# A change to a kernel

A Trainium2 kernel in raw Bass. Each change is traced through the code before it is run; then its result is given, and at the end why.

## The inputs

From the reference program:

~~~python
kernel_name = 'mk_recurrent_d1_jaxref_r4_74a9dc'
~~~

The reference program's inputs, by name, type and shape:

~~~text
L0_attn_x: float32 [8, 512, 256]
L0_attn_Wq: float32 [256, 256]
L0_attn_bq: float32 [256]
L0_attn_Wdown: float32 [256, 64]
L0_attn_bdown: float32 [64]
L0_attn_Wup: float32 [64, 512]
L0_attn_bup: float32 [512]
L0_attn_Wout: float32 [256, 256]
L0_attn_bout: float32 [256]
L0_ffn_W_qkv: float32 [256, 768]
L0_ffn_b_qkv: float32 [768]
L0_ffn_W_gate: float32 [256, 8]
L0_ffn_b_gate: float32 [8]
L0_ffn_W_experts: float32 [8, 256, 256]
L0_ffn_b_experts: float32 [8, 256]
~~~

## The kernel

This version passes the check below. Parts that the changes do not touch are left out, as marked.

~~~python
from contextlib import ExitStack
import concourse.bass as bass
from concourse import mybir
ALU = mybir.AluOpType
ACT = mybir.ActivationFunctionType
AX = mybir.AxisListType.X
F32 = mybir.dt.float32
F32R = mybir.dt.float32r
BF16 = mybir.dt.bfloat16
U32 = mybir.dt.uint32
P = 128
EPS = 1e-5
SLOTS = 16
GROUP = 4
# ... lines 15 to 19 left out
def wait(engine, semaphore, count):
    if not isinstance(count, int) or count > 0:
        engine.wait_ge(semaphore, count)
def wait_apart(engine, passed, semaphore, count):
    wait(engine, semaphore, count)
    if not isinstance(count, int):
        engine.sem_inc(passed, 1)
def front_bank_users(s, prev, body, nxt):
    early = late = None
    if s % 4 == 0 and body:
        early = "bias"
    if s % 4 == 1 and (prev if s == 1 else body):
        early = "attn"
    if s % 4 == 2 and (nxt if s == 14 else body):
        early = "max"
    if nxt:
        if s == 15:
            early = "latent"
# ... lines 38 to 40 left out
def build(nc, x, Wq, bq, Wdown, bdown, Wup, bup, Wout, bout, W_qkv, b_qkv, W_gate, b_gate, W_experts, b_experts, out):
    B, T, D = x.shape
    E = W_gate.shape[1]
    L = Wdown.shape[1]
    H = 16
    DH = D // H
    TILES = T // P
    CH = D // P
    HC = H // CH
    assert (TILES, CH, H, E, 2 * L, GROUP) == (4, 2, 16, 8, P, 4) and B % 2 == 0
    ROWS = PRODUCTS * DH + 3
    SCALE = float(DH) ** -0.5
    HALF = H * H * DH // 2
    STACKED = 16 * STACK_DMAS
# ... lines 55 to 61 stand in the diff
        def bank(name, shape):
            return ctx.enter_context(nc.psum_tensor(name, shape, F32))
        def sem(name):
            return ctx.enter_context(nc.semaphore(name))
        w_hi = sb("w_hi", [P, CH, NW], F32R)
# ... lines 67 to 73 stand in the diff
        eb_stage = scratch[0:4 * E, CH * NW + 2 * D:CH * NW + 3 * D]
        eb_low = scratch[0:4 * E, CH * NW + 3 * D:CH * NW + 4 * D].bitcast(F32R)
        probs = scratch[:, 0:4096].rearrange("p (s i q) -> p s i q", s=2, i=GROUP)
        prod = scratch[:, 4096:8192].rearrange("p (s n) -> p s n", s=2)
        assert CH * NW + 4 * D <= 8192
        ident = sb("ident", [P, P])
        iota = sb("iota", [P, TILES, E])
# ... lines 81 to 91 stand in the diff
        vareps = sb("vareps", [P, TILES])
        rstd = sb("rstd", [P, TILES])
        xT_hi = sb("xT_hi", [P, 2, CH, T], F32R)
        xT_lo = sb("xT_lo", [P, 2, CH, T], F32R)
        parts = sb("parts", [P, 2, 3, T], BF16)
        rest = sb("rest", [P, T])
        q_stack = sb("q_stack", [ROWS, H, T], BF16)
        k_stack = sb("k_stack", [ROWS, H, T], BF16)
        v_one = sb("v_one", [P, 2, TILES, H, DH + 1])
        logits = sb("logits", [P, TILES, E])
        gsum = sb("gsum", [P, TILES])
        gshift = sb("gshift", [P, TILES, E])
        gate = sb("gate", [P, TILES, E])
        top = sb("top", [P, TILES, 8])
        topi = sb("topi", [P, TILES, 8], U32)
        topf = sb("topf", [P, TILES, 2])
        pick = sb("pick", [P, 2, TILES, E])
# ... lines 109 to 115 stand in the diff
        mparts = sb("mparts", [16, 2, 3, P], BF16)
        av = sb("av", [P, T])
        arec = sb("arec", [P, TILES, GROUP])
        attn = sb("attn", [P, TILES, D])
        scaled = sb("scaled", [P, 2, D])
        z = sb("z", [P, 2, TILES, D])
        mq = sb("mq", [P, D])
        mkv = sb("mkv", [P, 2, 2, D])
        msc = sb("msc", [P, 2, H, H])
        mmax = sb("mmax", [P, H])
        msum = sb("msum", [P, H])
        mrec = sb("mrec", [P, 2, H])
        mo = sb("mo", [P, D])
        moT_hi = sb("moT_hi", [P, CH, P], F32R)
# ... lines 130 to 135 stand in the diff
        p_moe = bank("p_moe", [P, 2, D])
        p_mla = bank("p_mla", [P, 2 * D])
        p_front = bank("p_front", [P, T])
        names = """st_done max_scores_done av_done moe_done mq_done mkv_done moT_done wo_done xT_done qk_done v_done latent_done
            gateT_done bias_done maxT_done attnT_done
            exp_done part1_done part2_done xhi_done lat_hi_done gexp_done cT_done z_begun mexp_done mohi_done m1_done
            av_out tanh_done scaled_done whi_done
# ... lines 143 to 151 stand in the diff
        mrows = [sem("mrows0"), sem("mrows1")]
        xfin_loaded = [sem("xfin_loaded0"), sem("xfin_loaded1")]
        stored = [sem("stored0"), sem("stored1")]
# ... lines 155 to 157 left out
        def weight_views(w, start, width):
            if start != QK:
                return [(w[:, :, start:start + width], stage[:, :, start:start + width])]
            return [(w[:, c, QK:QK + width].rearrange("p (k d h) -> p k d h", d=DH, h=HC),
                     stage[:, c, QK:QK + width].rearrange("p (k h d) -> p k d h", d=DH, h=HC)) for c in range(CH)]
        def up_views(to, src):
# ... lines 164 to 169 stand in the diff
            for s in range(SLOTS):
                slot(0, s, 0, False, True, True)
            with engine.Fori(0, (B - 2) // 2) as i:
                for par in (1, 0):
                    for s in range(SLOTS):
# ... lines 175 to 181 stand in the diff
            return there, 16 * b + s + 6, ((s + 6) // 4) % 4, (s + 2) % 4
        @block.sync
        def _(sp):
            def sp_wait(semaphore, count):
                wait_apart(sp, S["sp_passed"], semaphore, count)
            def load_weights():
                sp.dma_start(x_in[:], x_v[0]).then_inc(S["x_loaded"], 16)
                for n, (start, width) in enumerate(pieces):
                    to = stage[:, :, start:start + width]
# ... lines 191 to 200 left out
                    else:
                        e = (start - EX) // D
                        srcs = [(to[:, :, 0:D], W_experts[e]), (to[:, :, D:2 * D], W_experts[e + 1])]
                    for dst, src in srcs:
                        sp.dma_start(dst, src.rearrange("(c p) n -> p c n", p=P)).then_inc(w_loaded[n], 16)
                    if start == QK:
                        for i in range(4):
                            src = b_qkv[(i % 2) * D + (i // 2) * P:][0:P].rearrange("(h d) -> d h", h=HC)
# ... lines 209 to 218 stand in the diff
                    sp.dma_start(eb_stage[E * r:E * r + E, :], b_experts).then_inc(w_loaded[-1], 16)
            def stack(c, b):
                sp_wait(S["part3_done"], 4 * b + 2 * c + 2)
                sp_wait(S["st_done"], 64 * b - (32 if c == 0 else 0))
                heads = slice(HC * c, HC * c + HC)
                for r in range(PRODUCTS):
                    for to, which, part in ((q_stack, 0, Q_PARTS[r]), (k_stack, 1, K_PARTS[r])):
                        sp.dma_start(to[DH * r:DH * r + DH, heads, :], parts[:, which, part, :]).then_inc(stacked[c], 16)
            def slot(b, s, par, prev, body, nxt):
                if s == 0 and body and nxt:
                    sp_wait(S["xT_done"], 4 * (b + 1))
                    sp.dma_start(x_in[:], x_v[b + 1]).then_inc(S["x_loaded"], 16)
                if s == 0 and body:
# ... lines 232 to 239 stand in the diff
                    g = (s // 4 + 1) % 4
                    n = 4 * b + s // 4 + 1
                    sp_wait(S["m3_done"], n + 1)
# ... lines 243 to 255 stand in the diff
        @block.tensor
        def _(pe):
            def front_bank_free(b, s, late, prev, body, nxt):
                at, name = s, front_bank_users(s, prev, body, nxt)[0] if late else None
                while at > 0 and not name:
                    at -= 1
                    name = next((user for user in reversed(front_bank_users(at, prev, body, nxt)) if user), None)
                if not name:
                    if isinstance(b, int) and b == -1:
                        return
                    if isinstance(b, int) and b == B:
                        pe.wait_ge(S["attn_out"], TILES * B - 1)
                    else:
                        pe.wait_ge(S["cT_done"], b + 1)
                    return
                t = at // 4
                semaphore, count = {
                    "attn": ("attn_out", 4 * b + t),
                    "bias": ("z_begun", 4 * b + t + 1),
                    "max": ("mrest_done", 4 * b + t + 2),
                    "xT": ("xlo_done", 4 * (b + 1) + at - 1),
                    "qk": ("rest_done", 4 * (b + 1) + QK_SLOT.get(at, 0) + 1),
                    "v": ("logits_out", 4 * (b + 1) + at - 8),
                    "latent": ("lat_lo_done", b + 2),
# ... lines 280 to 291 stand in the diff
            def x_tile(par, t):
                return lambda c: (xT_hi[:, par, c, P * t:P * t + P], xT_lo[:, par, c, P * t:P * t + P])
            def x_row(par):
                return lambda c: (xT_hi[:, par, c, :], xT_lo[:, par, c, :])
# ... lines 296 to 306 left out
            def front(b, s, par, name):
                b1, par1 = b + 1, 1 - par
                if name == "attn":
                    wait(pe, S["av_out"], 4 * b + s // 4)
                    for qt in range(TILES):
                        last = pe.transpose(p_front[:, P * qt:P * qt + P], av[:, P * qt:P * qt + P], ident[:])
                    last.then_inc(S["attnT_done"], 1)
                if name == "bias":
# ... lines 315 to 321 stand in the diff
                    pe.transpose(p_front[0:16, 0:P], negmax[:, g % 2, :], ident[:]).then_inc(S["maxT_done"], 1)
                if name == "xT":
                    t = s - 2
                    wait(pe, S["xn_done"], 4 * b1 + t + 1)
                    for c in range(CH):
                        last = pe.transpose(p_front[:, P * c:P * c + P], x_in[:, t, P * c:P * c + P], ident[:])
                    last.then_inc(S["xT_done"], 1)
                if name == "qk":
                    i = QK_SLOT[s]
                    start = QK + (i % 2) * D + (i // 2) * P
                    if i == 0:
                        wait(pe, S["xlo_done"], 4 * b1 + 4)
# ... lines 334 to 340 stand in the diff
                    wait(pe, S["cparts_done"], 2 * (b1 + 1))
                    for t in range(TILES):
                        last = pe.transpose(p_front[0:4 * E, P * t:P * t + P],
                                            c_parts[:, t, :, :].rearrange("p r e -> p (r e)"), ident[:])
                    last.then_inc(S["gateT_done"], 1)
            def mla_early(b, t, j, body):
                tile = 4 * b + t
                if j == 1:
                    wait(pe, S["mo_out"], tile - 1)
                    wait(pe, S["mkv_out"], tile + 1 if body else TILES * B)
                    for c in range(CH):
                        last = pe.transpose(p_mla[:, P * c:P * c + P], mo[:, P * c:P * c + P], ident[:])
                    last.then_inc(S["moT_done"], 1)
# ... lines 354 to 360 stand in the diff
                if s == 1:
                    wait(pe, S["v_out"], 4 * b + 4)
                if j == 0:
                    wait(pe, S["av_out"], 4 * b + t)
                for i in range(GROUP):
                    last = pe.matmul(p_av[32 * i:32 * i + DH + 1, :], v_one[:, par, j, GROUP * t + i, :],
                                     probs[:, (s - 1) % 2, i, :], start=(j == 0), stop=(j == 3))
                last.then_inc(S["av_done"], 1)
            def slot(b, s, par, prev, body, nxt):
# ... lines 370 to 373 left out
                early, late = front_bank_users(s, prev, body, nxt)
                if there and mi == 0 and mg in (0, 2):
                    wait(pe, stacked[mg // 2], STACKED * (b + 1 + (1 if mg == 0 else 0)))
                if body:
                    if j == 0:
                        wait(pe, mrows[t % 2], 48 * (2 * b + t // 2 + 1))
                    if s == 0 and isinstance(b, int) and b == 0:
                        pe.wait_ge(S["wlo_done"], len(pieces) + 1)
                    scores_t(b, t, j, s, 0)
                    scores_t(b, t, j, s, 1)
# ... lines 384 to 396 stand in the diff
                if j == 0 and body:
                    wait(pe, S["mq_out"], tile + 1)
# ... lines 399 to 405 stand in the diff
                if body:
                    wait(pe, S["scaled_done"], 2 * n)
                    split_matmul(p_moe[:].rearrange("p e f -> p (e f)"), x_tile(par, t), weights(EX + 512 * j, 512), "moe_done")
                if late:
                    front_bank_free(b, s, True, prev, body, nxt)
# ... lines 411 to 420 stand in the diff
            batches(pe, slot)
        @block.scalar
        def _(act):
            def exponentials(b, s, par, i):
                n = 64 * b + 4 * s + i
                wait(act, S["st_done"], n + 1)
                if i == 0:
                    wait(act, S["av_done"], 16 * b + s - 1)
                act.activation(probs[:, s % 2, i, :], p2[i % 2][:, :], ACT.Exp, scale=SCALE).then_inc(S["exp_done"], 1)
            def front(b, s, par, name):
                b1, par1 = b + 1, 1 - par
                if name == "bias":
                    t = s // 4
                    wait(act, S["bias_done"], 4 * b + t + 1)
                    if s == 0:
                        wait(act, S["g_done"], 4 * (b - 1))
                    act.activation(z[:, par, t, :], p_front[:, 0:D], ACT.Copy).then_inc(S["z_begun"], 1)
                if name == "max":
                    g = (s // 4 + 1) % 4
                    n = 4 * b + s // 4 + 1
                    wait(act, S["maxT_done"], n + 1)
                    wait(act, mrows[g % 2], 48 * (2 * b + (s // 4 + 1) // 2))
                    act.activation(mparts[:, g % 2, 0, :], p_front[0:16, 0:P], ACT.Copy).then_inc(S["m1_done"], 1)
                if name == "xT":
                    t = s - 2
                    wait(act, S["xT_done"], 4 * b1 + t + 1)
                    if t == 0:
                        wait(act, S["moe_done"], 16 * b)
                        wait(act, S["mq_done"], 4 * b)
                    act.activation(xT_hi[:, par1, :, P * t:P * t + P], p_front[:, 0:D].rearrange("p (c n) -> p c n", c=CH),
                                   ACT.Copy).then_inc(S["xhi_done"], 1)
                if name == "qk":
                    i = QK_SLOT[s]
                    n = 4 * b1 + i
                    wait(act, S["qk_done"], n + 1)
                    if i >= 2:
                        wait(act, stacked[0], STACKED * (b1 + 1))
# ... lines 458 to 470 stand in the diff
                tile = 4 * b + t
                early, late = front_bank_users(s, prev, body, nxt)
                if body:
                    exponentials(b, s, par, 0)
                    exponentials(b, s, par, 1)
                if nxt and s - 1 in QK_SLOT:
                    i = QK_SLOT[s - 1]
                    wait(act, S["rest_done"], 4 * (b + 1) + i + 1)
                    act.activation(parts[:, i % 2, 1, :], rest[:], ACT.Copy).then_inc(S["part2_done"], 1)
                if j == 1 and (prev if t <= 1 else body):
# ... lines 481 to 486 stand in the diff
                    act.activation(av[:], p_av[:, :], ACT.Copy).then_inc(S["av_out"], 1)
                if early:
                    front(b, s, par, early)
# ... lines 490 to 495 stand in the diff
                        wait(act, S["moe_added" if k else "moe_one"], n)
                        act.activation(scaled[:, k, :], p_moe[:, k, :], ACT.Copy,
                                       scale=combine[:, par, t, e:e + 1]).then_inc(S["scaled_done"], 1)
                if late:
                    front(b, s, par, late)
                if j == 3 and body:
                    wait(act, S["mshift_done"], tile + 1)
                    act.activation(msc[:, t % 2], msc[:, t % 2], ACT.Exp, scale=SCALE).then_inc(S["mexp_done"], 1)
                if s == 13 and nxt:
                    wait(act, S["gshift_done"], b + 2)
                    act.activation(gate[:], gshift[:], ACT.Exp).then_inc(S["gexp_done"], 1)
                if prev and 4 <= s <= 7:
                    f = s - 4
# ... lines 509 to 514 stand in the diff
                for to, src in weight_views(w_hi, start, width):
                    last = act.activation(to, src, ACT.Copy)
                last.then_inc(S["whi_done"], 1)
            act.wait_ge(w_loaded[-2], 32)
            for to, src in up_views(up_hi[:], up_stage):
# ... lines 520 to 530 stand in the diff
            def row_max(u, mg, mi, qt):
                wait(dve, S["max_scores_done"], 4 * u + qt + 1)
                if mi == 0 and qt == 0:
# ... lines 534 to 539 left out
            def sum_scores(tile, m, lo):
                wait(dve, S["score_products"], 2 * tile + lo + 1)
                if lo == 0:
                    wait(dve, S["value_products"], 2 * tile - 2)
# ... lines 544 to 546 left out
                wait(dve, S["value_products"], 2 * tile + lo + 1)
# ... lines 548 to 551 left out
            def front(b, s, par, name):
                b1, par1 = b + 1, 1 - par
# ... lines 554 to 566 left out
                if name == "max":
# ... lines 568 to 575 left out
                    dve.tensor_tensor(mparts[:, g % 2, 2, :], mrest[:], mparts[:, g % 2, 1, :], ALU.subtract).then_inc(S["m3_done"], 1)
                if name == "xT":
# ... lines 578 to 580 left out
                    dve.tensor_tensor(xT_lo[at], p_front[:, 0:D].rearrange("p (c n) -> p c n", c=CH), xT_hi[at].bitcast(F32),
                                      ALU.subtract).then_inc(S["xlo_done"], 1)
                if name == "qk":
                    i = QK_SLOT[s]
                    n = 4 * b1 + i
                    wait(dve, S["part1_done"], n + 1)
# ... lines 587 to 601 stand in the diff
                                             in1=latent[L:P, :].bitcast(F32), op0=ALU.add, op1=ALU.subtract).then_inc(S["lat_lo_done"], 1)
            def gate_softmax(b1):
                wait(dve, S["logits_out"], 4 * b1 + 4)
                dve.tensor_reduce(gsum[:], logits[:], AX, ALU.max).then_inc(S["gmax_done"], 1)
                wait(dve, S["gmax_done"], b1 + 1)
                wait(dve, S["combine_done"], b1)
                dve.tensor_tensor(gshift[:], logits[:], gsum[:].unsqueeze(2).broadcast_to([P, TILES, E]), ALU.subtract).then_inc(S["gshift_done"], 1)
            def gate_top(b, b1, par1):
                wait(dve, S["gexp_done"], b1 + 1)
                dve.tensor_reduce(gsum[:], gate[:], AX, ALU.add).then_inc(S["gsum_done"], 1)
# ... lines 612 to 637 left out
                dve.tensor_tensor(c_parts[:, :, 1::2, :], combine[:, par1, :, :].unsqueeze(2).broadcast_to(both),
                                  c_hi[:].bitcast(F32).unsqueeze(2).broadcast_to(both), ALU.subtract).then_inc(S["cparts_done"], 1)
            def slot(b, s, par, prev, body, nxt):
                t, j = s // 4, s % 4
                tile = 4 * b + t
                two_before = prev if t <= 1 else body
                b1, par1 = b + 1, 1 - par
                there, u, mg, mi = max_unit(b, s, body, nxt)
                u_group[0] = 4 * b + (s + 6) // 4
                early, late = front_bank_users(s, prev, body, nxt)
                if there:
                    row_max(u, mg, mi, 0)
# ... lines 650 to 659 stand in the diff
                if j == 0 and two_before:
                    sum_values(tile - 2, 1)
                if j == 0 and (prev if t == 0 else body):
                    wait(dve, S["msum_done"], tile)
                    wait(dve, S["mo_out"], tile - 2)
                    dve.reciprocal(mrec[:, (t - 1) % 2, :], msum[:]).then_inc(S["mrec_done"], 1)
                if j == 0 and two_before:
                    wait(dve, S["values_reduced"], 2 * tile - 2)
                    wait(dve, S["mrec_done"], tile - 1)
                    dve.tensor_tensor(mo[:].rearrange("p (h d) -> p h d", h=H), mo[:].rearrange("p (h d) -> p h d", h=H),
                                      mrec[:, t % 2, :].unsqueeze(2).broadcast_to([P, H, DH]), ALU.mult).then_inc(S["mo_out"], 1)
                if j == 1 and two_before:
                    wait(dve, S["mohi_done"], tile - 1)
                    wait(dve, S["wo_done"], tile - 2)
# ... lines 674 to 679 left out
                if j == 3 and body:
# ... lines 681 to 684 left out
                    dve.tensor_tensor(msc[:, t % 2], msc[:, t % 2], mmax[:].unsqueeze(2).broadcast_to([P, H, H]), ALU.subtract).then_inc(S["mshift_done"], 1)
                if there:
                    row_max(u, mg, mi, 2)
# ... lines 688 to 699 stand in the diff
                        dve.bn_stats(stats[:, k, :], x_in[:, k, :]).then_inc(S["stats_done"], 1)
# ... lines 701 to 719 stand in the diff
                    gate_top(b, b1, par1)
                if prev and 4 <= s <= 7:
                    f = s - 4
                    n = 4 * (b - 1) + f
                    wait(dve, S["tanh_done"], n + 1)
                    dve.scalar_tensor_tensor(out=th[:, f % 2, :], in0=th[:, f % 2, :], scalar=1.0, in1=z[:, 1 - par, f, :],
                                             op0=ALU.add, op1=ALU.mult).then_inc(S["g_done"], 1)
                    wait(dve, S["g_done"], n + 1)
                    wait(dve, S["s_out"], n + 1)
                    dve.scalar_tensor_tensor(out=th[:, f % 2, :], in0=th[:, f % 2, :], scalar=0.5, in1=s_mla[:, f, :],
                                             op0=ALU.mult, op1=ALU.mult).then_inc(S["w_done"], 1)
            dve.memset(p_av[:, :], 0.0).then_inc(S["av_zeroed"], 1)
            for n, (start, width) in enumerate(pieces):
                dve.wait_ge(S["whi_done"], n + 1)
                for (to, src), (high, _) in zip(weight_views(w_lo, start, width), weight_views(w_hi, start, width)):
                    last = dve.tensor_tensor(to, src, high.bitcast(F32), ALU.subtract)
                last.then_inc(S["wlo_done"], 1)
            dve.wait_ge(S["whi_done"], len(pieces) + 1)
            for (to, src), (high, _) in zip(up_views(up_lo[:], up_stage), up_views(up_hi[:], up_stage)):
# ... lines 739 to 747 stand in the diff
        def _(pool):
            def score_product(tile, m, lo):
                heads = slice(8 * lo, 8 * lo + 8)
                shape = [P, 8, H, H]
                if lo == 0:
                    wait(pool, S["mkv_out"], tile + 1)
# ... lines 754 to 758 left out
            def value_product(tile, m, lo, body):
                heads = slice(8 * lo, 8 * lo + 8)
                shape = [P, 8, H, H]
# ... lines 762 to 776 left out
                pool.tensor_tensor(z_tile, z_tile, scaled[:, 0, :], ALU.add).then_inc(S["moe_one"], 1)
                wait(pool, S["moe_one"], n + 1)
                pool.tensor_tensor(z_tile, z_tile, scaled[:, 1, :], ALU.add).then_inc(S["moe_added"], 1)
            def slot(b, s, par, prev, body, nxt):
# ... lines 781 to 785 left out
                if prev if s == 0 else body:
                    add_experts(n - 1, tile - (1 if j == 0 else 0), z[:, 1 - par, 3, :] if s == 0 else z[:, par, (s - 1) // 4, :], j == 1)
                if nxt and s == 1:
                    wait(pool, S["meanvar_done"], 4 * (b1 + 1))
                    wait_apart(pool, S["pool_passed"], S["rstd_done"], b1)
                    pool.tensor_scalar(vareps[:], meanvar[:, :, 1], EPS, None, ALU.add).then_inc(S["ve_done"], 1)
# ... lines 792 to 797 stand in the diff
                    pool.tensor_tensor(parts[:, i % 2, 2, :], rest[:], parts[:, i % 2, 1, :], ALU.subtract).then_inc(S["part3_done"], 1)
                if j == 0 and before:
# ... lines 800 to 803 left out
                    value_product(tile - 1, (t - 1) % 2, 1, body)
                if prev and s == 2:
# ... lines 806 to 813 stand in the diff
            pool.memset(ident[:], 0.0).then_inc(S["ident_zeroed"], 1)
            pool.wait_ge(S["ident_zeroed"], 1)
            pool.affine_select(out=ident[:], in_=ident[:], compare_op=ALU.not_equal, fill=1.0, base=0,
                               pattern=[[-1, P]], channel_multiplier=1).then_inc(S["consts_done"], 1)
            pool.memset(half[:], -0.5).then_inc(S["half_done"], 1)
            pool.iota(iota[:], pattern=[[0, TILES], [1, E]], base=0, channel_multiplier=0,
                      allow_small_or_imprecise_dtypes=True).then_inc(S["iota_done"], 1)
            for p in range(2):
                pool.memset(v_one[:, p, :, :, DH:DH + 1], 1.0).then_inc(S["vones_done"], 1)
            pool.wait_ge(S["vones_done"], 2)
# ... lines 824 to 843 left out
~~~

## The check

Each version is built for the chip and then run in the instruction-level simulator with its race detector on. The run must end, and the outputs must be finite and agree with the reference within bounds. A version can fail by a data race, a semaphore race, a deadlock, NaN or inf, wrong values, a read of memory that it has not written, or a refusal by the build. The simulator fills memory that was never written with NaN and refuses most reads of bytes that still belong to an earlier tile.

## Change 1, to the kernel above

~~~diff
--- before.py
+++ after.py
@@ -55,7 +55,8 @@
     QK, VG, DD, MQ, EX, WO = 0, 512, 776, 904, 1160, 3208
     NW = WO + D
     pieces = [(QK, 512), (VG, D + E), (DD, 2 * L), (MQ, D)] + [(EX + 512 * e, 512) for e in range(E // 2)] + [(WO, D)]
-    PIECE = {start: n + 1 for n, (start, _) in enumerate(pieces)}
+    BQ, BUP, BVG, BOUT = 0, D, 3 * D, 4 * D + E
+    NB = BOUT + D
     with ExitStack() as ctx:
         def sb(name, shape, dt=F32):
             return ctx.enter_context(nc.sbuf_tensor(name, shape, dt))
@@ -67,7 +68,11 @@
         w_lo = sb("w_lo", [P, CH, NW], F32R)
         up_hi = sb("up_hi", [P, 2 * D], F32R)
         up_lo = sb("up_lo", [P, 2 * D], F32R)
-        eb = sb("eb", [4 * E, D], F32R)
+        rows = sb("rows", [4 * E + 2, NB + P], F32R)
+        eb = rows[0:4 * E, 0:D]
+        cT = rows[0:4 * E, D:D + T]
+        bias = rows[4 * E:4 * E + 2, 0:NB]
+        ones = rows[4 * E:4 * E + 2, NB:NB + P]
         scratch = sb("scratch", [P, 8192])
         stage = scratch[:, 0:CH * NW].rearrange("p (c n) -> p c n", c=CH)
         up_stage = scratch[:, CH * NW:CH * NW + 2 * D]
@@ -81,11 +86,8 @@
         half = sb("half", [P, TILES])
         bqk = sb("bqk", [P, 4])
         bdd = sb("bdd", [P, 1])
-        bq_all = sb("bq_all", [P, D])
-        bup_all = sb("bup_all", [P, 2 * D])
-        bvg_all = sb("bvg_all", [P, D + E])
-        bout_all = sb("bout_all", [P, D])
         x_in = sb("x_in", [P, TILES, D])
+        shift = sb("shift", [P, 2, TILES])
         x_fin = sb("x_fin", [P, 2, D])
         stats = sb("stats", [P, TILES, 6])
         meanvar = sb("meanvar", [P, TILES, 2])
@@ -109,7 +111,6 @@
         combine = sb("combine", [P, 2, TILES, E])
         c_hi = sb("c_hi", [P, TILES, E], F32R)
         c_parts = sb("c_parts", [P, TILES, 4, E])
-        cT = sb("cT", [4 * E, T], F32R)
         latent = sb("latent", [P, T], F32R)
         negmax = sb("negmax", [P, 2, 16])
         mrest = sb("mrest", [16, P])
@@ -130,6 +131,8 @@
         moT_lo = sb("moT_lo", [P, CH, P], F32R)
         s_mla = sb("s_mla", [P, TILES, D])
         th = sb("th", [P, 2, D])
+        bias_stage = z[4 * E:4 * E + 2].rearrange("p a t d -> p (a t d)")[:, 0:NB]
+        bias_low = q_stack[4 * E:4 * E + 2].rearrange("r h t -> r (h t)")[:, 0:2 * NB].bitcast(F32R)
         p1 = [bank(f"p1_{i}", [P, T]) for i in range(2)]
         p2 = [bank(f"p2_{i}", [P, T]) for i in range(2)]
         p_av = bank("p_av", [P, T])
@@ -143,9 +146,9 @@
             max_done stats_done meanvar_done xn_done xlo_done rest_done v_out logits_out gmax_done gshift_done gsum_done grec_done
             gate_done top_done topi_done topf_done pick_done picks_done combine_done chi_done clo_done cparts_done
             lat_lo_done mrest_done m2_done m3_done arec_done attn_out mq_out mkv_out scores_reduced values_reduced mmax_done mshift_done msum_done
-            mrec_done mo_out molo_done s_out g_done w_done wlo_done eblo_done av_zeroed
-            score_products value_products moe_one moe_added ve_done rstd_done part3_done z_ready res_done consts_done ident_zeroed iota_done half_done ones_done
-            x_loaded bup_done dve_passed pool_passed sp_passed vones_done eb_ready bias_loaded""".split()
+            mrec_done mo_out molo_done s_out g_done w_done wlo_done eblo_done bhi_done blo_done ones_out av_zeroed
+            score_products value_products moe_one moe_added ve_done rstd_done neg_done shift_done part3_done z_ready res_done consts_done ident_zeroed iota_done half_done ones_done
+            x_loaded dve_passed pool_passed sp_passed vones_done eb_ready bias_loaded""".split()
         S = {n: sem(n) for n in names}
         w_loaded = [sem(f"w_loaded{n}") for n in range(len(pieces) + 2)]
         stacked = [sem("stacked0"), sem("stacked1")]
@@ -164,6 +167,9 @@
             src = src.rearrange("p (h r d) -> p r h d", r=2, d=DH)
             return [(to[:, 0:D].rearrange("p (h d) -> p h d", h=H), src[:, 0]),
                     (to[:, D:2 * D].rearrange("p (d h) -> p h d", h=H), src[:, 1])]
+        def bias_views(to, src):
+            return ([(to[:, BQ:BUP], src[:, BQ:BUP]), (to[:, BVG:NB], src[:, BVG:NB])]
+                    + up_views(to[:, BUP:BVG], src[:, BUP:BVG]))
         def batches(engine, slot):
             for s in range(SLOTS):
                 slot(-1, s, 1, False, False, True)
@@ -175,7 +181,7 @@
                         slot(2 * i + (1 if par else 2), s, par, True, True, True)
             for s in range(SLOTS):
                 slot(B - 1, s, 1, True, True, False)
-            for s in range(8):
+            for s in range(9):
                 slot(B, s, 0, True, False, False)
         def max_unit(b, s, body, nxt):
             there = body if s <= 9 else nxt
@@ -209,10 +215,10 @@
                             sp.dma_start(bqk[:, i:i + 1], src, allow_slow_non_contiguous=True).then_inc(S["bias_loaded"], 16)
                         for r in range(2):
                             sp.dma_start(bdd[L * r:L * r + L, :], bdown.rearrange("(a n) -> n a", a=1), allow_slow_non_contiguous=True).then_inc(S["bias_loaded"], 16)
-                        for dst, src in ((bvg_all[:, 0:D], b_qkv[2 * D:3 * D]), (bvg_all[:, D:D + E], b_gate), (bq_all[:], bq),
-                                         (rest[:], bup), (bout_all[:], bout)):
-                            n_src = src.shape[0]
-                            sp.dma_start(dst, src.rearrange("(a n) -> a n", a=1).broadcast_to([P, n_src])).then_inc(S["bias_loaded"], 16)
+                        for start_b, src in ((BQ, bq), (BUP, bup), (BVG, b_qkv[2 * D:3 * D]), (BVG + D, b_gate), (BOUT, bout)):
+                            width_b = src.shape[0]
+                            sp.dma_start(bias_stage[:, start_b:start_b + width_b],
+                                         src.rearrange("(a n) -> a n", a=1).broadcast_to([2, width_b])).then_inc(S["bias_loaded"], 16)
                 for r in range(2):
                     sp.dma_start(up_stage[L * r:L * r + L, :], Wup).then_inc(w_loaded[-2], 16)
                 for r in range(4):
@@ -232,8 +238,8 @@
                     stack(1, b)
                 if s == 8 and nxt:
                     stack(0, b + 1)
-                if prev and 3 <= s <= 6:
-                    t = s - 3
+                if prev and 4 <= s <= 7:
+                    t = s - 4
                     sp_wait(stored[t % 2], 16 * (2 * (b - 1) + t // 2))
                     sp.dma_start(x_fin[:, t % 2, :], x_v[b - 1][:, t, :]).then_inc(xfin_loaded[t % 2], 16)
                 if s % 4 == 2 and (nxt if s == 14 else body):
@@ -243,13 +249,15 @@
                     for r in range(3):
                         row = PRODUCTS * DH + r
                         sp.dma_start(q_stack[row:row + 1, GROUP * g:GROUP * g + GROUP, :], mparts[:, g % 2, r, :]).then_inc(mrows[g % 2], 16)
-                if prev and 4 <= s <= 7:
-                    t = s - 4
+                if prev and 5 <= s <= 8:
+                    t = s - 5
                     sp_wait(S["res_done"], 4 * (b - 1) + t + 1)
                     sp.dma_start(out_v[b - 1][:, t, :], x_fin[:, t % 2, :]).then_inc(stored[t % 2], 16)
             load_weights()
             sp.wait_ge(S["eblo_done"], 1)
             sp.dma_start(eb[2 * E:4 * E, :].bitcast(F32), eb_low[2 * E:4 * E, :].bitcast(F32)).then_inc(S["eb_ready"], 16)
+            sp.wait_ge(S["blo_done"], 1)
+            sp.dma_start(bias[1:2, :].bitcast(F32), bias_low[1:2, :].bitcast(F32)).then_inc(S["eb_ready"], 16)
             batches(sp, slot)
             for p in range(2):
                 sp.wait_ge(stored[p], 16 * 2 * B)
@@ -280,12 +288,14 @@
                     "gateT": ("cT_done", b + 2),
                 }[name]
                 wait(pe, S[semaphore], count)
-            def split_matmul(to, xs, ws, done=None):
+            def split_matmul(to, xs, ws, done, column=None):
                 n = 0
                 for c in range(CH):
                     for i, j in ((0, 0), (0, 1), (1, 0)):
-                        last = pe.matmul(to, xs(c)[i], ws(c)[j], start=(n == 0), stop=(n == 3 * CH - 1))
+                        last = pe.matmul(to, xs(c)[i], ws(c)[j], start=(n == 0), stop=(column is None and n == 3 * CH - 1))
                         n += 1
+                if column is not None:
+                    last = pe.matmul(to, ones, bias[:, column:column + to.shape[-1]], start=False, stop=True)
                 last.then_inc(S[done], 1)
             def weights(start, width):
                 return lambda c: (w_hi[:, c, start:start + width], w_lo[:, c, start:start + width])
@@ -315,7 +325,7 @@
                     if s == 0:
                         wait(pe, S["cT_done"], b + 1)
                     t = s // 4
-                    pe.matmul(p_front[:, 0:D], cT[:, P * t:P * t + P], eb[:], start=True, stop=True).then_inc(S["bias_done"], 1)
+                    pe.matmul(p_front[:, 0:D], cT[:, P * t:P * t + P], eb, start=True, stop=True).then_inc(S["bias_done"], 1)
                 if name == "max":
                     g = (s // 4 + 1) % 4
                     wait(pe, S["max_done"], 16 * (4 * b + s // 4 + 2))
@@ -334,7 +344,7 @@
                         wait(pe, S["xhi_done"], 4 * b1 + 4)
                     split_matmul(p_front[:, :], weights(start, P), x_row(par1), "qk_done")
                 if name == "v":
-                    split_matmul(p_front[:, 0:D + E], x_tile(par1, s - 9), weights(VG, D + E), "v_done")
+                    split_matmul(p_front[:, 0:D + E], x_tile(par1, s - 9), weights(VG, D + E), "v_done", BVG)
                 if name == "latent":
                     split_matmul(p_front[:, :], weights(DD, 2 * L), x_row(par1), "latent_done")
                 if name == "gateT":
@@ -354,7 +364,7 @@
                 if j == 2:
                     wait(pe, S["molo_done"], tile - 1)
                     wait(pe, S["mohi_done"], tile - 1)
-                    split_matmul(p_mla[:, 0:D], lambda c: (moT_hi[:, c, :], moT_lo[:, c, :]), weights(WO, D), "wo_done")
+                    split_matmul(p_mla[:, 0:D], lambda c: (moT_hi[:, c, :], moT_lo[:, c, :]), weights(WO, D), "wo_done", BOUT)
             def values(b, s, par):
                 t, j = ((s - 1) // 4) % 4, (s - 1) % 4
                 wait(pe, S["exp_done"], 4 * (16 * b + s))
@@ -384,13 +394,13 @@
                 if there:
                     max_scores(u, mg, mi, 0)
                     max_scores(u, mg, mi, 1)
+                if early:
+                    front_bank_free(b, s, False, prev, body, nxt)
+                    front(b, s, par, early)
                 if j in (1, 2) and (prev if t <= 1 else body):
                     mla_early(b, t, j, body)
                 if prev if s == 0 else body:
                     values(b, s, 1 - par if s == 0 else par)
-                if early:
-                    front_bank_free(b, s, False, prev, body, nxt)
-                    front(b, s, par, early)
                 if body:
                     scores_t(b, t, j, s, 2)
                     scores_t(b, t, j, s, 3)
@@ -399,7 +409,8 @@
                     if s == 0:
                         wait(pe, S["lat_lo_done"], b + 1)
                     pe.matmul(p_mla[:, :], latent[:, P * t:P * t + P], up_hi[:], start=True, stop=False)
-                    pe.matmul(p_mla[:, :], latent[:, P * t:P * t + P], up_lo[:], start=False, stop=True).then_inc(S["mkv_done"], 1)
+                    pe.matmul(p_mla[:, :], latent[:, P * t:P * t + P], up_lo[:], start=False, stop=False)
+                    pe.matmul(p_mla[:, :], ones, bias[:, BUP:BUP + 2 * D], start=False, stop=True).then_inc(S["mkv_done"], 1)
                 if there:
                     max_scores(u, mg, mi, 2)
                     max_scores(u, mg, mi, 3)
@@ -411,10 +422,11 @@
                     front(b, s, par, late)
                 if j == 3 and (nxt if t == 3 else body):
                     wait(pe, S["s_out"], tile - 1)
-                    split_matmul(p_mla[:, 0:D], x_tile(1 - par, 0) if t == 3 else x_tile(par, t + 1), weights(MQ, D), "mq_done")
+                    split_matmul(p_mla[:, 0:D], x_tile(1 - par, 0) if t == 3 else x_tile(par, t + 1), weights(MQ, D), "mq_done", BQ)
             pe.wait_ge(S["consts_done"], 1)
             pe.wait_ge(S["wlo_done"], len(pieces) + 1)
-            pe.wait_ge(S["eb_ready"], 16)
+            pe.wait_ge(S["eb_ready"], 32)
+            pe.wait_ge(S["ones_out"], 1)
             pe.wait_ge(S["ones_done"], 1)
             pe.wait_ge(S["av_zeroed"], 1)
             pe.wait_ge(S["vones_done"], 2)
@@ -458,13 +470,23 @@
                     else:
                         wait(act, stacked[1], STACKED * b1)
                     act.activation(parts[:, i % 2, 0, :], p_front[:, :], ACT.Identity, bias=bqk[:, i:i + 1]).then_inc(S["part1_done"], 1)
+                if name == "v":
+                    t = s - 9
+                    wait(act, S["v_done"], 4 * b1 + t + 1)
+                    if t == 0:
+                        wait(act, S["av_done"], 16 * b)
+                    act.activation(v_one[:, par1, t, :, 0:DH], p_front[:, 0:D].rearrange("p (h d) -> p h d", h=H),
+                                   ACT.Copy).then_inc(S["v_out"], 1)
+                    if t == 0:
+                        wait(act, S["gshift_done"], b1)
+                    act.activation(logits[:, t, :], p_front[:, D:D + E], ACT.Copy).then_inc(S["logits_out"], 1)
                 if name == "latent":
                     wait(act, S["latent_done"], b1 + 1)
                     wait(act, S["mkv_done"], 4 * b1)
                     act.activation(latent[:], p_front[:, :], ACT.Identity, bias=bdd[:, 0:1]).then_inc(S["lat_hi_done"], 1)
                 if name == "gateT":
                     wait(act, S["gateT_done"], b1 + 1)
-                    act.activation(cT[:], p_front[0:4 * E, :], ACT.Copy).then_inc(S["cT_done"], 1)
+                    act.activation(cT, p_front[0:4 * E, :], ACT.Copy).then_inc(S["cT_done"], 1)
             def slot(b, s, par, prev, body, nxt):
                 t, j = s // 4, s % 4
                 n = 16 * b + s
@@ -481,6 +503,13 @@
                     wait(act, S["moT_done"], tile - 1)
                     wait(act, S["wo_done"], tile - 2)
                     act.activation(moT_hi[:], p_mla[:, 0:D].rearrange("p (c n) -> p c n", c=CH), ACT.Copy).then_inc(S["mohi_done"], 1)
+                if j == 2 and (prev if t <= 1 else body):
+                    wait(act, S["wo_done"], tile - 1)
+                    if t >= 2:
+                        wait(act, S["w_done"], tile - 5)
+                    else:
+                        wait(act, S["w_done"], 4 * (b - 1))
+                    act.activation(s_mla[:, (t - 2) % 4, :], p_mla[:, 0:D], ACT.Copy).then_inc(S["s_out"], 1)
                 if j == 0 and (prev if t == 0 else body):
                     wait(act, S["av_done"], n)
                     wait(act, S["attnT_done"], 4 * b + t - 1)
@@ -490,6 +519,11 @@
                 if body:
                     exponentials(b, s, par, 2)
                     exponentials(b, s, par, 3)
+                if j == 0 and body:
+                    wait(act, S["mkv_done"], tile + 1)
+                    wait(act, S["value_products"], 2 * tile - 2)
+                    act.activation(mkv[:, t % 2].rearrange("p r n -> p (r n)"), p_mla[:, :], ACT.Copy).then_inc(S["mkv_out"], 1)
+                if body:
                     wait(act, S["moe_done"], n + 1)
                     for k in range(2):
                         e = 2 * j + k
@@ -509,6 +543,16 @@
                     wait(act, S["z_ready"], b)
                     wait(act, S["res_done"], 4 * (b - 1) + max(f - 1, 0))
                     act.activation(th[:, f % 2, :], z[:, 1 - par, f, :], ACT.Tanh, scale=0.5).then_inc(S["tanh_done"], 1)
+                if nxt and 1 <= s <= 4:
+                    k = s - 1
+                    if k == 0:
+                        wait(act, S["shift_done"], b + 2)
+                    act.activation(x_in[:, k, :], x_in[:, k, :], ACT.Identity, bias=shift[:, 1, k:k + 1],
+                                   scale=rstd[:, k:k + 1]).then_inc(S["xn_done"], 1)
+                if j == 3 and (nxt if t == 3 else body):
+                    wait(act, S["mq_done"], tile + 2)
+                    wait(act, S["score_products"], 2 * tile + 2)
+                    act.activation(mq[:], p_mla[:, 0:D], ACT.Copy).then_inc(S["mq_out"], 1)
             for n, (start, width) in enumerate(pieces):
                 two = start in (VG, DD) or EX <= start < WO
                 act.wait_ge(w_loaded[n], 32 if two else 16)
@@ -520,11 +564,11 @@
                 last = act.activation(to, src, ACT.Copy)
             last.then_inc(S["whi_done"], 1)
             act.wait_ge(w_loaded[-1], 64)
-            act.activation(eb[:], eb_stage, ACT.Copy).then_inc(S["whi_done"], 1)
+            act.activation(eb, eb_stage, ACT.Copy).then_inc(S["whi_done"], 1)
             act.wait_ge(S["bias_loaded"], 16 * 11)
-            for to, src in up_views(bup_all[:], rest[:]):
+            for to, src in bias_views(bias, bias_stage):
                 last = act.activation(to, src, ACT.Copy)
-            last.then_inc(S["bup_done"], 1)
+            last.then_inc(S["bhi_done"], 1)
             batches(act, slot)
         @block.vector
         def _(dve):
@@ -587,15 +631,6 @@
                     wait(dve, S["part3_done"], n)
                     dve.scalar_tensor_tensor(out=rest[:], in0=p_front[:, :], scalar=bqk[:, i:i + 1], in1=parts[:, i % 2, 0, :],
                                              op0=ALU.add, op1=ALU.subtract).then_inc(S["rest_done"], 1)
-                if name == "v":
-                    t = s - 9
-                    wait(dve, S["v_done"], 4 * b1 + t + 1)
-                    if t == 0:
-                        wait(dve, S["av_done"], 16 * b)
-                        wait(dve, S["gshift_done"], b1)
-                    dve.tensor_tensor(v_one[:, par1, t, :, 0:DH], p_front[:, 0:D].rearrange("p (h d) -> p h d", h=H),
-                                      bvg_all[:, 0:D].rearrange("p (h d) -> p h d", h=H), ALU.add).then_inc(S["v_out"], 1)
-                    dve.tensor_tensor(logits[:, t, :], p_front[:, D:D + E], bvg_all[:, D:D + E], ALU.add).then_inc(S["logits_out"], 1)
                 if name == "latent":
                     wait(dve, S["lat_hi_done"], b1 + 1)
                     dve.scalar_tensor_tensor(out=latent[L:P, :], in0=p_front[L:P, :], scalar=bdd[L:P, 0:1],
@@ -650,10 +685,6 @@
                     row_max(u, mg, mi, 1)
                 if early:
                     front(b, s, par, early)
-                if j == 0 and body:
-                    wait(dve, S["mq_done"], tile + 1)
-                    wait(dve, S["score_products"], 2 * tile)
-                    dve.tensor_tensor(mq[:], p_mla[:, 0:D], bq_all[:], ALU.add).then_inc(S["mq_out"], 1)
                 if j == 0 and (prev if t == 0 else body):
                     wait(dve, S["mexp_done"], tile)
                     dve.tensor_reduce(msum[:], msc[:, (t - 1) % 2], AX, ALU.add).then_inc(S["msum_done"], 1)
@@ -688,12 +719,6 @@
                     row_max(u, mg, mi, 3)
                 if late:
                     front(b, s, par, late)
-                if nxt and 1 <= s <= 4:
-                    k = s - 1
-                    if k == 0:
-                        wait(dve, S["rstd_done"], b1 + 1)
-                    dve.tensor_scalar(x_in[:, k, :], x_in[:, k, :], meanvar[:, k, 0:1], rstd[:, k:k + 1],
-                                      ALU.subtract, ALU.mult).then_inc(S["xn_done"], 1)
                 if nxt and s == 0:
                     wait(dve, S["x_loaded"], 16 * (b1 + 1))
                     for k in range(TILES):
@@ -701,19 +726,9 @@
                     wait(dve, S["stats_done"], 4 * (b1 + 1))
                     wait_apart(dve, S["dve_passed"], S["xn_done"], 4 * b1)
                     wait_apart(dve, S["dve_passed"], S["ve_done"], b1)
+                    wait_apart(dve, S["dve_passed"], S["neg_done"], b1)
                     for k in range(TILES):
                         dve.bn_aggr(meanvar[:, k, :], stats[:, k, :]).then_inc(S["meanvar_done"], 1)
-                if j == 0 and body:
-                    wait(dve, S["mkv_done"], tile + 1)
-                    wait(dve, S["value_products"], 2 * tile - 2)
-                    dve.tensor_tensor(mkv[:, t % 2].rearrange("p r n -> p (r n)"), p_mla[:, :], bup_all[:], ALU.add).then_inc(S["mkv_out"], 1)
-                if j == 2 and two_before:
-                    wait(dve, S["wo_done"], tile - 1)
-                    if t >= 2:
-                        wait(dve, S["w_done"], tile - 5)
-                    else:
-                        wait(dve, S["w_done"], 4 * (b - 1))
-                    dve.tensor_tensor(s_mla[:, (t - 2) % 4, :], p_mla[:, 0:D], bout_all[:], ALU.add).then_inc(S["s_out"], 1)
                 if s == 13 and nxt:
                     gate_softmax(b1)
                 if s == 14 and nxt:
@@ -739,9 +754,14 @@
                 last = dve.tensor_tensor(to, src, high.bitcast(F32), ALU.subtract)
             last.then_inc(S["wlo_done"], 1)
             dve.wait_ge(S["whi_done"], len(pieces) + 2)
-            dve.tensor_tensor(eb_low, eb_stage, eb[:].bitcast(F32), ALU.subtract).then_inc(S["eblo_done"], 1)
+            dve.tensor_tensor(eb_low, eb_stage, eb.bitcast(F32), ALU.subtract).then_inc(S["eblo_done"], 1)
             dve.wait_ge(S["bias_loaded"], 16 * 11)
-            dve.wait_ge(S["bup_done"], 1)
+            dve.wait_ge(S["consts_done"], 1)
+            dve.tensor_scalar(ones, ident[4 * E:4 * E + 2, :], 0.0, 1.0, ALU.mult, ALU.add).then_inc(S["ones_out"], 1)
+            dve.wait_ge(S["bhi_done"], 1)
+            for (to, src), (high, _) in zip(bias_views(bias_low, bias_stage), bias_views(bias, bias_stage)):
+                last = dve.tensor_tensor(to, src, high.bitcast(F32), ALU.subtract)
+            last.then_inc(S["blo_done"], 1)
             dve.wait_ge(S["iota_done"], 1)
             batches(dve, slot)
         @block.gpsimd
@@ -792,6 +812,11 @@
                     wait(pool, S["ve_done"], b1 + 1)
                     wait(pool, S["xn_done"], 4 * b1)
                     pool.tensor_tensor(rstd[:], vareps[:], half[:], ALU.pow).then_inc(S["rstd_done"], 1)
+                    wait_apart(pool, S["pool_passed"], S["shift_done"], b1)
+                    pool.tensor_scalar(shift[:, 0, :], meanvar[:, :, 0], -1.0, None, ALU.mult).then_inc(S["neg_done"], 1)
+                    wait(pool, S["rstd_done"], b1 + 1)
+                    wait(pool, S["neg_done"], b1 + 1)
+                    pool.tensor_tensor(shift[:, 1, :], shift[:, 0, :], rstd[:], ALU.mult).then_inc(S["shift_done"], 1)
                 if nxt and s - 1 in QK_SLOT:
                     i = QK_SLOT[s - 1]
                     wait(pool, S["part2_done"], 4 * b1 + i + 1)
@@ -806,8 +831,8 @@
                     wait(pool, S["attn_out"], 4 * b)
                     wait(pool, S["moe_added"], 16 * b)
                     pool.tensor_tensor(z[:, 1 - par], z[:, 1 - par], attn[:], ALU.add).then_inc(S["z_ready"], 1)
-                if prev and 4 <= s <= 7:
-                    f = s - 4
+                if prev and 5 <= s <= 8:
+                    f = s - 5
                     wait(pool, S["w_done"], 4 * (b - 1) + f + 1)
                     wait(pool, xfin_loaded[f % 2], 16 * (2 * (b - 1) + f // 2 + 1))
                     pool.tensor_tensor(x_fin[:, f % 2, :], th[:, f % 2, :], x_fin[:, f % 2, :], ALU.add).then_inc(S["res_done"], 1)
~~~

### Trace

1. The diff, in order.
- Constants: `PIECE` goes; BQ=0, BUP=256, BVG=768, BOUT=1032, NB=1288 (D=256, E=8).
- `rows` [34, 1416] F32R holds `eb`, `cT`, `bias`, `ones`; four bias tiles and two old tensors go; `shift` is added.
- `bias_stage` sits in `z` and `bias_low` in `q_stack`, both at partitions 32-33.
- Semaphores: +bhi_done, blo_done, ones_out, neg_done, shift_done; -bup_done.
- `bias_views`; tail of 9 slots.
- SP: bias loads; x_fin load and store one slot later; a second `eb_ready` DMA.
- PE: a bias matmul for v, wo, mq and mkv; the early front moves ahead of `mla_early` and `values`; `eb_ready` 32, `ones_out`.
- ACT: takes v/logits, s_mla, mkv, mq and normalisation from DVE.
- DVE: loses those; computes `ones` and `bias_low`.
- Pool: computes shift; residual moves to slots 5-8.

2. Space and views. `rows` takes 1416*4 = 5664 bytes per partition and `shift` 32. Removed are eb 1024, bq 1024, bup 2048, bvg 1056, bout 1024 and cT 2048, 8224 in all, so SBUF use falls. `cT` ends at column 768 of partitions 0-31; `bias` and `ones` own partitions 32-33, so the views are disjoint. `bias_stage` needs 1288 of 2048 floats; `bias_low` needs 2576 of 8192 bf16 elements. The bitcast doubles the element size over a contiguous, even run, which is aligned. Semaphores come to about 120, against the 256 on the core, of which some are reserved.

3. Is every bias byte written before its first read? The DMAs cover [0,256), [256,768), [768,1024), [1024,1032), [1032,1288). Count on `bias_loaded`: 4 bqk + 2 bdd + 5 = 11, matching `16 * 11`. ACT writes all four views of `bias`, then increments `bhi_done`. DVE waits for that and subtracts; both `bias_views` lists have the same order, BUP permutation included. SP waits for `blo_done` and copies row 1 over partition 33. Row 32 is then the high part, row 33 the low part, and `ones` adds them. PE waits for `eb_ready` 32, the full sum of both DMAs, so sharing that semaphore cannot satisfy the wait early.

4. Can staging be overwritten early? `z` is first written by ACT after `bias_done`, which PE produces only after `eb_ready`. The heads DMA into `q_stack` waits for `part3_done`, which follows qk_done, also behind PE's setup waits. `rest` is no longer used for staging. Any initial fill of `q_stack` would be in lines left out, so nothing is concluded from them.

5. Operand legality. `ones` and `bias` both start at partition 32, K=2, a legal row position. Widths are 264, 256, 256 and 512, each within one bank. The DVE inputs for `bias_low` all start in quadrant 1. Is a K=2 matmul after K=128 ones in one bank a row-tile collision? The Trainium skill ties that to different row tiles of one tiling mode and says matmuls start and complete in program order; these are one accumulation chain with start only on the first, with has_written set over the same columns. No fault appears here.

6. p_mla's cycle, tile 0. At b=-1, s=15, tile=-1: PE's mq makes mq_done 1; ACT waits tile+2 = 1 and score_products 0, then mq_out = 1. At s=0 PE waits mq_out 1 and issues mkv; ACT waits mkv_done 1, and mkv_out = 1. At s=1 PE waits mkv_out 1 in the body branch. At s=3 PE issues mq, ACT waits mq_done 2 and score_products 2. The latter needs both products of tile 0. ACT's earlier `mshift_done` wait in this slot already requires the tile's scores, so it adds no backward dependence. For tile 5 the counts are 7 and 12: consistent.

7. Is s_out sound on ACT? At j=2 count tile-1 is needed from wo_done and produced as s_out; PE's mq at j=3 waits for s_out tile-1. Slot 10 of batch b waits w_done 4b-3, produced at DVE slot 4. PE slot 2 orders scores, max, early front, then wo; early `max` needs max_done 32 at b=0, units 0-7, finished in slot 1. ACT blocking on wo_done before its own `max` copy therefore closes no cycle.

8. PE's moved front. Slot 0: bias goes before `values`; ACT's av copy waits av_done 16b, which PE issues next without needing z_begun. Slot 1: attn waits z_begun and av_out from ACT slot 0, both ahead of ACT's moT wait. The suspected loop is not there.

9. Removed DVE waits. `wo_done` tile-1 at j=2 used to imply moT_done before later writes of `mo`; DVE's j=1 line `wait(dve, S["mohi_done"], tile - 1)` still implies it, since ACT's moT copy waits moT_done tile-1. The p_mla read for molo remains guarded by PE's wait on `molo_done`.

10. Normalisation. Pool slot 1: rstd after `xn_done` 4*b1; neg; then shift[:,1] after rstd_done and neg_done b1+1. ACT waits shift_done b+2 = b1+1, covering rstd too. x*rstd + (-mean*rstd) is the same formula. DVE's next meanvar write waits `xn_done`, `ve_done` and `neg_done`, covering the new reader. The shift[:,1] overwrite is behind `xn_done`. PE's xT in slot 2 follows ACT's slot 1.

11. v and logits. ACT copies v_one, then logits; p_front is freed by `logits_out`, the later of two reads on a FIFO queue. gshift_done b1 protects logits. Slots 9-12 give 4 logits before the DVE softmax at slot 13.

12. Residual shift. ACT tanh f=2 at slot 6 waits res_done 4(b-1)+1, from Pool slot 5. SP slot 6 load 2 waits stored[0], whose store was issued in slot 5. Tail slot 8 carries f=3: Pool adds, SP stores; with body and nxt false, the other engines' printed conditions are false there. Final waits of 16*2*B per parity match.

13. Weighing. No printed wait is unmet or missing. `PIECE` could be named in an unprinted line, which is not evidence. The riskiest access is PE's read of `bias` row 33 after its DMA, closed by `pe.wait_ge(S["eb_ready"], 32)`; the partition-32 matmul and the size-changing bitcast are the remaining build risk. The forecast is a pass.

Verdict before the run: it passes the check (chance of passing: 75 in 100).

### Result

The version failed with a data race.

~~~text
PsumBankConflict: PSUM bank conflict (core 0): PE WRITE(p_mla) and the earlier Activation READ(p_mla) both use PSUM bank 6, partitions 0-31, and nothing orders them: the earlier instruction is Activation instruction #1283 and engine PE is only synchronized with Activation instructions through #1282.
Prior Instruction I-6050 : ACT Activation wait:S[w_done]>=28 out=[dt.float32@s_mla_set+512:[[1024, 128], [1, 256]]] in=[dt.float32@p_mla_set:[[512, 128], [1, 256]], 0, 1, 0] func=ActivationFunctionType.Copy  update:S[s_out]++1
Current Instruction I-4048 :  PE Matmult wait:S[mkv_out]>=32 out=[dt.float32@p_mla_set:[[512, 128], [1, 128]]] in=[dt.float32@ident_set:[[128, 128], [1, 128]], dt.float32@mo_set:[[256, 128], [1, 128]]] start_tensor_calc=True stop_tensor_calc=True is_transpose=True tile_size=(128, 128) tile_position=(0, 0) 
~~~

## Trying a fix

The message sets PE's write of `p_mla`, a transpose of `mo` waiting on `mkv_out` >= 32, against an ACT read waiting on `w_done` >= 28. With TILES * B = 32, B is 8; 4 * (b - 1) = 28 gives b = 8, and `s_mla` offset 512 is index 2, so t = 0: the read belongs to tail slot 2 and makes `s_out` 31. PE's next `p_mla` write is slot 5, tile 33. In the body, `mq` at j == 3 waits for `s_out`, but the tail issues no `mq`. Previously DVE read the bank before producing `mo_out` 32; moving that copy to ACT removed the order. A repair can supply `s_out` tile - 2 before the tail's `moT` transpose. Tail slot 1 lacks `mq` likewise, ordered only through `exp_done`; one line serves both.

~~~diff
--- before.py
+++ after.py
@@ -359,4 +359,6 @@
                     wait(pe, S["mo_out"], tile - 1)
                     wait(pe, S["mkv_out"], tile + 1 if body else TILES * B)
+                    if not body:
+                        wait(pe, S["s_out"], tile - 2)
                     for c in range(CH):
                         last = pe.transpose(p_mla[:, P * c:P * c + P], mo[:, P * c:P * c + P], ident[:])
~~~

Tail slots 1 and 5 now wait for `s_out` 30 and 31, the exact counts of the preceding reads. ACT reaches 31 after PE's `wo_done` 31 from slot 2, so no cycle closes. The next increment, 32, needs `wo_done` 32, which PE issues after its wait, so no semaphore race appears. Body batches keep the `mq` wait. The remaining risk is a fault in tail slots 6 to 8 that this one hid; their printed counts agree, so a pass is likely. Chance of passing: 87 in 100.

The patched version passed the check.

The run confirms that the added `s_out` wait closes the reported conflict; the patched version was not run on a chip. The patch cures the fault. In tail slot 1 the wait is redundant: the try's "ordered only through `exp_done`" is false, since the "attn" front there also waits for `av_out` 32. The try's "Body batches keep the `mq` wait" does not hold in slot 15 of batch 7, where `nxt` is false and no `mq` is issued; the read in slot 14 of that batch is ordered by the same `av_out` wait. It gives up only PE's chance to write the bank during ACT's copy, and no part of the change.

## Why change 1 failed

The rule comes from the Trainium skill's PSUM page: TensorE and ScalarE accesses to one bank and quadrant must be ordered. In the passing kernel one DVE queue made both the read and the later `mo_out`, so the PE wait on `mo_out` covered it. On a chip an overlap raises PSUM_COLLISION and can spoil the read, and the transpose could overwrite unread output. Whether timing makes them meet there is not run.

The trace in hindsight. Step 7 asked "Is s_out sound on ACT?" but followed `s_out` only to PE's mq at j=3, a line that does not run in tail slot 3. Step 6 closed slot 1 "in the body branch" and never tried `TILES * B`, the tail's operand of the same wait. For tile 0 its claim is also false: at b=0 `prev` is false, so `mla_early` does not run in slot 1. There `values` in slot 2, through its wait for `exp_done` 8, orders ACT's mkv copy before mq. Step 9 listed removed waits but not the order that DVE's queue had given between the `s_mla` read and `mo_out`. Step 12 tested the other engines' conditions only at slot 8 of the tail.

Running `j in (1, 2) and (prev if t <= 1 else body)` for s=1, 2 and 5 at b=B shows the gap. Slot 1 is covered by the moved "attn" front, because ACT raises `av_out` to 32 after its last copy of batch 7. Slot 5 has no front and no such wait.

Step 13's "No printed wait is unmet or missing" is therefore false.

To carry over. When a PSUM access moves to another engine, look for each access to that bank and quadrant, a read included, whose order with it came from the old engine's queue, and recheck it in the body, the prologue and the tail, where the waits of skipped blocks are absent.
